# A change to a kernel

A Trainium2 kernel in raw Bass for eight cores. Each change is traced through the code before it is run; then its result is given, and at the end why.

## The inputs

From the reference program:

~~~python
kernel_name = 'mk_macaron_d1_jaxref_1024_02a5f0'
def setup_inputs(seed: int = 0):
    np.random.seed(seed)
    _w = jnp.asarray
    def _L0_attn_setup():
        import jax, jax.numpy as jnp
        import numpy as np
        D_MODEL = 1024
        N_HEADS = 16
        HEAD_DIM = D_MODEL // N_HEADS
        key = jax.random.key(seed)
        ks = jax.random.split(key, 9)
        B, T = (2, 2048)
        s = 1.0 / np.sqrt(D_MODEL)
        x = jax.random.normal(ks[0], (B, T, D_MODEL), dtype=jnp.float32)
        Wq = jax.random.uniform(ks[1], (D_MODEL, D_MODEL), jnp.float32, -s, s)
        bq = jax.random.uniform(ks[2], (D_MODEL,), jnp.float32, -s, s)
        Wk = jax.random.uniform(ks[3], (D_MODEL, D_MODEL), jnp.float32, -s, s)
        bk = jax.random.uniform(ks[4], (D_MODEL,), jnp.float32, -s, s)
        Wv = jax.random.uniform(ks[5], (D_MODEL, D_MODEL), jnp.float32, -s, s)
        bv = jax.random.uniform(ks[6], (D_MODEL,), jnp.float32, -s, s)
        Wp = jax.random.uniform(ks[7], (D_MODEL, D_MODEL), jnp.float32, -s, s)
        bp = jax.random.uniform(ks[8], (D_MODEL,), jnp.float32, -s, s)
        return {'x': x, 'Wq': Wq, 'bq': bq, 'Wk': Wk, 'bk': bk, 'Wv': Wv, 'bv': bv, 'Wp': Wp, 'bp': bp}
    _L0_attn_in = _L0_attn_setup()
    def _L0_ffn_setup():
        import jax, jax.numpy as jnp
        import numpy as np
        E = 8
        K = 2
        D = 1024
        B, N = (4, 4096)
        DC = 512
        key = jax.random.key(seed)
        ks = jax.random.split(key, 6)
        x = jax.random.normal(ks[0], (B, N, D), jnp.float32)
        cond = jax.random.normal(ks[1], (B, N, DC), jnp.float32)
        mask = jnp.ones((B, N), jnp.float32)
        W_shared = jax.random.normal(ks[2], (D, D), jnp.float32) * 0.02
        W_expert = jax.random.normal(ks[3], (D, D), jnp.float32) * 0.02
        W_gate = jax.random.normal(ks[4], (D, E - 1), jnp.float32) * 0.02
        bias = jnp.zeros((D,), jnp.float32)
        return dict(x=x, cond=cond, mask=mask, W_shared=W_shared, W_expert=W_expert, W_gate=W_gate, bias=bias)
    _L0_ffn_in = _L0_ffn_setup()
    _d = {
        "L0_attn_x": _L0_attn_in["x"],
        "L0_attn_Wq": _L0_attn_in["Wq"],
        "L0_attn_bq": _L0_attn_in["bq"],
        "L0_attn_Wk": _L0_attn_in["Wk"],
        "L0_attn_bk": _L0_attn_in["bk"],
        "L0_attn_Wv": _L0_attn_in["Wv"],
        "L0_attn_bv": _L0_attn_in["bv"],
        "L0_attn_Wp": _L0_attn_in["Wp"],
        "L0_attn_bp": _L0_attn_in["bp"],
        "L0_ffn_cond": _L0_ffn_in["cond"],
        "L0_ffn_mask": _L0_ffn_in["mask"],
        "L0_ffn_W_shared": _L0_ffn_in["W_shared"],
        "L0_ffn_W_expert": _L0_ffn_in["W_expert"],
        "L0_ffn_W_gate": _L0_ffn_in["W_gate"],
        "L0_ffn_bias": _L0_ffn_in["bias"],
    }
    _x0 = _d["L0_attn_x"]
    _d["L0_attn_x"] = jax.random.normal(jax.random.fold_in(jax.random.key(seed), 1), (16, 2048, 1024), dtype=_x0.dtype)
    del _x0
    return _d
~~~

## The kernel

This version passes the check below. Parts that the changes do not touch are left out, as marked.

~~~python
import contextlib
import numpy as np
import concourse.bass as bass
import concourse.mybir as mybir
from concourse.bass_utils import run_bass_kernel_spmd
F32 = mybir.dt.float32
BF16 = mybir.dt.bfloat16
AF = mybir.ActivationFunctionType
ALU = mybir.AluOpType
AX = mybir.AxisListType
D = 1024
SEQ = 2048
NSEQ = 2
NCHUNK = 8
NTILE = 32
DCN = 8
HPN = 8
EPS = 1e-5
SCALE = 0.125
BOUND = -0.55 * SCALE
NXA = 6
NXC = 8
NXN = 4
NQK = 4
NST = 6
QUADS_HP = 20
NQUAD = NSEQ * HPN * QUADS_HP
def quad(k):
    hpg, r = divmod(k, QUADS_HP)
    s, hp = divmod(hpg, HPN)
    c = 0
    while r >= 2 * (c + 1):
        r -= 2 * (c + 1)
        c += 1
    return s, hp, c, 2 * r, hpg * 4 + c
def is_first(k):
    return quad(k)[3] == 0
def is_end(k):
    s, hp, c, j, u = quad(k)
    return j == 4 * c + 2
def is_diag(k):
    s, hp, c, j, u = quad(k)
    return j >= 4 * c
def k_off(c, j):
    return max(0, j - 4 * c) * 128
def ffn_order(l, i):
    out = []
    for t in range(4):
        for h in range(2):
            out.append(("f", l, 4 * i + t, h))
        if t:
            out.append(("sx", l, 4 * i + t - 1))
    out.append(("sx", l, 4 * i + 3))
    return out
def qkv_order(i):
    return ([("q", i, hp) for hp in range(HPN)] + [("k", i, hp) for hp in range(HPN)]
            + [("v", 4 * i + t, h) for t in range(4) for h in range(2)])
def a_order():
    parts = [[], []]
    o = parts[0]
# ... lines 61 to 84 left out
    for i in range(1, 9):
        if i == 5:
            o = parts[1]
        x = qkv_order(i - 1)
        aux = {k: [] for k in range(24)}
        if i < 8:
            aux[1].append(("r", 1, i))
            for t in range(4):
                aux[2 + t].append(("a", 1, 4 * i + t))
                aux[6 + t].append(("t", 1, 4 * i + t))
        if i < 7:
            for t in range(4):
                aux[4 + t].append(("ld", 4 * i + 4 + t))
                aux[8 + t].append(("st", 4 * i + 4 + t))
                aux[13 + t].append(("a", 0, 4 * i + 4 + t))
                aux[16 + t].append(("t", 0, 4 * i + 4 + t))
            aux[12].append(("r", 0, i + 1))
            aux[20].append(("ga", 0, i + 1))
            aux[22].append(("gb", 0, i + 1))
        for k, e in enumerate(x):
# ... lines 105 to 109 left out
            if k == 9:
                o.append(("n", 0, i - 1))
            if k == 17:
                o.append(("n", 1, i - 1))
        if i in (4, 8):
            o += [("b1", i // 4 - 1), ("b2", i // 4 - 1)]
        if i < 7:
            o += ffn_order(0, i + 1)
    return parts
def c_order():
    parts = [[], []]
    for i in range(9):
        o = parts[0] if i < 4 else parts[1]
        if i < 8:
            if i in (0, 4):
                o += [("ol", i)] + [("xl", 4 * i + t) for t in range(4)]
            for t in range(4):
                for h in range(2):
                    o.append(("p", 4 * i + t, h))
                    if i and t + h == 1:
                        o.append(("gb" if t else "ga", 1, i - 1))
            if i not in (3, 7):
                o += [("ol", i + 1)]
        rest = [("r", 2, i)] + [("a", 2, 4 * i + t) for t in range(4)] if i < 8 else []
        trs = [("t", 2, 4 * i + t) for t in range(4)] if i < 8 else []
        if i == 8:
            o += [("ga", 1, 7), ("gb", 1, 7)]
        if i:
            for e in ffn_order(1, i - 1):
                o.append(e)
                if e[0] == "f" and rest:
                    o.append(rest.pop(0))
        o += rest + trs
        if i < 7 and i + 1 != 4:
            o += [("xl", 4 * i + 4 + t) for t in range(4)]
    return parts
HEAVY = ("q", "k", "v", "f", "p")
def merge(quads, other, lead, tail):
    out = []
    weight = sum(e[0] in HEAVY for e in other)
    n, done, pos = len(quads) - tail, 0, 0
    while pos < len(other) and done < lead:
        done += other[pos][0] in HEAVY
        out.append(other[pos])
        pos += 1
    base = done
    for m, k in enumerate(quads):
        out.append(("qd", k))
        if k and is_end(k - 1):
            out.append(("oe", quad(k - 1)[4]))
        if k >= 3 and is_end(k - 3):
            out.append(("os", quad(k - 3)[4]))
        if k % QUADS_HP == 1 and (k // QUADS_HP + 1) % HPN:
            out.append(("al", k // QUADS_HP + 1))
        want = min(weight, base + (weight - base) * (m + 1) / n)
        while pos < len(other) and (done < want or other[pos][0] not in HEAVY):
            if other[pos][0] in HEAVY and done + 0.5 > want:
                break
            done += other[pos][0] in HEAVY
            out.append(other[pos])
            pos += 1
        if is_diag(k):
            out.append(("mk", k))
        if k and is_end(k - 1):
            out.append(("bc", quad(k - 1)[4]))
        if pos == len(other) and k // QUADS_HP == HPN - 1 and ("al", HPN) not in out:
            out.append(("al", HPN))
    assert pos == len(other)
    return out
def make_order():
    a0, a1 = a_order()
    c0, c1 = c_order()
    half = NQUAD // 2
    o = a0 + [("al", 0)]
    o += merge(range(half), a1, 6, 12)
    o += merge(range(half, NQUAD), c0, 0, 2)
    last = quad(NQUAD - 1)[4]
    o += [("qd", NQUAD), ("oe", last), ("bc", last), ("os", last)]
    return o + c1
ORDER = make_order()
SHARED = {}
# ... lines 191 to 194 left out
XNUSE = {}
# ... lines 196 to 198 left out
XNENTRY = {v: k for k, v in XNUSE.items()}
def qk_n(i, hp, is_k):
    return 16 * i + 8 * is_k + hp
def build_program():
    nc = bass.Bass("TRN2", target_bir_lowering=False)
    x_in = nc.dram_tensor("x", [NSEQ * SEQ, D], F32, kind="ExternalInput").ap()
    out = nc.dram_tensor("out", [NSEQ * SEQ, D], F32, kind="ExternalOutput").ap()
    wts = nc.dram_tensor("wts", [D, D], F32, kind="ExternalInput").ap()
    wte = nc.dram_tensor("wte", [D, D], F32, kind="ExternalInput").ap()
    wtq = nc.dram_tensor("wtq", [D, D], F32, kind="ExternalInput").ap()
    wtk = nc.dram_tensor("wtk", [D, D], F32, kind="ExternalInput").ap()
    wtv = nc.dram_tensor("wtv", [D, D], F32, kind="ExternalInput").ap()
    wtp = nc.dram_tensor("wtp", [D, D], F32, kind="ExternalInput").ap()
    wg = nc.dram_tensor("wg", [D, 7], F32, kind="ExternalInput").ap()
    b_q = nc.dram_tensor("b_q", [1, D], F32, kind="ExternalInput").ap()
    b_k = nc.dram_tensor("b_k", [1, D], F32, kind="ExternalInput").ap()
    b_v = nc.dram_tensor("b_v", [1, D], F32, kind="ExternalInput").ap()
    b_p = nc.dram_tensor("b_p", [1, D], F32, kind="ExternalInput").ap()
    b_f = nc.dram_tensor("b_f", [1, D], F32, kind="ExternalInput").ap()
    x1d = nc.dram_tensor("x1d", [NTILE, 128, D], F32, kind="Internal").ap()
    qd = nc.dram_tensor("qd", [NSEQ, HPN, 128, SEQ], BF16, kind="Internal").ap()
    kd = nc.dram_tensor("kd", [NSEQ, HPN, 128, SEQ], BF16, kind="Internal").ap()
    vd = nc.dram_tensor("vd", [NSEQ, 16, 128, D], BF16, kind="Internal").ap()
    od = nc.dram_tensor("od", [NSEQ, 4, HPN, 128, 512], BF16, kind="Internal").ap()
    with contextlib.ExitStack() as st:
        def sb(name, shape, dt):
            return st.enter_context(nc.sbuf_tensor(name, shape, dt))
        def sem(name):
            return st.enter_context(nc.semaphore(name))
        WF = sb("WF", [128, DCN, D], BF16)
        WP = sb("WP", [128, DCN, D], BF16)
        WQKV = sb("WQKV", [128, 3, DCN, D], BF16)
        WGT = sb("WGT", [128, DCN, 7], BF16)
        WGS = sb("WGS", [128, DCN, 7], F32)
        BQ = sb("BQ", [128, DCN], F32)
        BK = sb("BK", [128, DCN], F32)
        BV = sb("BV", [128, D], BF16)
        BP = sb("BP", [128, D], BF16)
        BF = sb("BF", [128, D], BF16)
        TRI = sb("TRI", [128, 128], BF16)
        IDE = sb("IDE", [128, 128], BF16)
        ONES = sb("ONES", [128, 128], BF16)
        SEL = sb("SEL", [128, 2, 128], BF16)
        BD = sb("BD", [128, 2, 32], BF16)
        ATT = sb("ATT", [128, 2, 3 * SEQ], BF16)
        PT = sb("PT", [128, 2, 4, 512], BF16)
        OS = sb("OS", [128, 2, 512], F32)
        DSB = sb("DSB", [128, 2, 512], BF16)
        LNR = sb("LNR", [128, 512], F32)
        RR = sb("RR", [128, 2, 512], F32)
        OTT = sb("OTT", [128, 2, 512], BF16)
        XC = sb("XC", [128, NXA, D], F32)
        XN = sb("XN", [128, NXN, D], BF16)
        XT1 = sb("XT1", [128, DCN, 512], BF16)
        XT2 = sb("XT2", [128, 2, DCN, 512], BF16)
        QKS = sb("QKS", [128, NQK, 512], BF16)
        SQ = sb("SQ", [128, 8, 512], BF16)
        VST = sb("VST", [128, 2, D], BF16)
        BNS = sb("BNS", [128, 2, 12], F32)
        MV = sb("MV", [128, 3, 2, 4, 2], F32)
        LV = sb("LV", [128, 3, 4], F32)
        RS = sb("RS", [128, 3, 2, 4], F32)
        GM = sb("GM", [128, 4], F32)
        GD = sb("GD", [128, 4, 8], F32)
        GE = sb("GE", [128, 4, 8], F32)
        G8 = sb("G8", [128, 4, 8], F32)
        GT = sb("GT", [128, 4], F32)
        GR = sb("GR", [128, 4], F32)
        GW = sb("GW", [128, 4, 2], F32)
        GG = sb("GG", [128, 4], F32)
        NQN = sb("NQN", [128, 2, 4], F32)
        NM = sb("NM", [128, 2], F32)
        NV = sb("NV", [128, 1], F32)
        DG = sb("DG", [128, 128], BF16)
        MB = sb("MB", [128, NSEQ, 4, 2], F32)
        PS = st.enter_context(nc.psum_tensor("PS", [128, 8, 512], F32))
        S_BANK, O_BANK, D_BANK, SH_BANK = 0, 4, 5, 6
        OTC = WQKV[:, 0, :, :].rearrange("p c (b f) -> p b c f", b=2)
        XCC = WQKV[:, 1:3, :, :].bitcast(F32).rearrange("p a c f -> p (a c) f").rearrange(
            "p (n m) f -> p n (m f)", n=NXC)
        STG = ATT[:, :, :].bitcast(F32).rearrange("p a f -> p (a f)").rearrange("p (n f) -> p n f", n=NST)
        BST = XT2[:, :, :, :].bitcast(F32).rearrange("p a c f -> p (a c f)").rearrange("p (n f) -> p n f", n=4)
        def xtile(l, n):
            return XC[:, n % NXA, :] if l < 2 else XCC[:, n % NXC, :]
        def sbank(e):
            return PS[:, SH_BANK + SHARED[e][0], :]
# ... lines 285 to 293 left out
        d_v = [sem("d_v%d" % i) for i in range(2)]
        d_al = [sem("d_al%d" % i) for i in range(2)]
        d_os = [sem("d_os%d" % i) for i in range(2)]
        d_ol = [sem("d_ol%d" % i) for i in range(2)]
# ... lines 298 to 300 left out
        p_pv = sem("p_values")
# ... lines 302 to 305 left out
        v_mk = sem("v_mask")
# ... lines 307 to 312 left out
        a_ex = sem("a_exp")
# ... lines 314 to 317 left out
        def filled(e, entry):
            b, m = SHARED[entry]
            e.wait_ge(p_sh[b], m + 1)
        def read_out(e, entry):
            b, m = SHARED[entry]
            e.wait_ge(r_sh[b], m + 1)
        def was_filled(instr, entry):
            instr.then_inc(p_sh[SHARED[entry][0]], 1)
        def was_read(instr, entry):
            instr.then_inc(r_sh[SHARED[entry][0]], 1)
        def diag_units(k):
            full, r = divmod(k, QUADS_HP)
            n = 16 * full
            for kk in range(k - r, k):
                n += 2 * is_diag(kk)
            return n
        def gpsimd_program(e):
            n = 0
            def const(instr):
                nonlocal n
                instr.then_inc(g_c, 1)
                n += 1
                e.wait_ge(g_c, n)
            const(e.memset(TRI[:, :], 0.0))
            const(e.affine_select(out=TRI[:, :], in_=TRI[:, :], compare_op=ALU.is_gt,
                                  fill=1.0, base=0, pattern=[[-1, 128]], channel_multiplier=1))
            const(e.memset(IDE[:, :], 0.0))
            const(e.affine_select(out=IDE[:, :], in_=IDE[:, :], compare_op=ALU.not_equal,
                                  fill=1.0, base=0, pattern=[[-1, 128]], channel_multiplier=1))
            const(e.memset(ONES[:, :], 1.0))
            const(e.memset(SEL[:, :, :], 0.0))
            const(e.memset(SEL[0:64, 0, 0:64], 1.0 / 32))
            const(e.memset(SEL[64:128, 0, 64:128], 1.0 / 32))
            const(e.memset(SEL[0:32, 1, 0:64], 1.0 / 32))
            const(e.memset(SEL[64:96, 1, 64:128], 1.0 / 32))
            const(e.memset(BD[:, :, :], 0.0))
            for b in range(2):
                const(e.memset(BD[0:64, b, 2 * b:2 * b + 1], 1.0))
                const(e.memset(BD[64:128, b, 2 * b + 1:2 * b + 2], 1.0))
            const(e.memset(GE[:, :, :], 0.0))
            assert n == G_CONST
            done = 0
            for en in ORDER:
                if en[0] == "a" and en[1] != 1:
                    l, m = en[1], en[2]
                    e.wait_ge(v_c, V_CONST)
                    e.wait_ge(v_a[l], m + 1)
                    x = xtile(l, m)
                    e.tensor_tensor(x, x, BF[:, :], ALU.add).then_inc(g_b[l], 1)
                elif en[0] == "xl":
                    m = en[1]
                    e.wait_ge(d_xc[m % NXC], 16 * (m // NXC + 1))
                    x = xtile(2, m)
                    e.tensor_tensor(x, x, BP[:, :], ALU.add).then_inc(g_b[1], 1)
                elif en[0] in ("q", "k"):
                    m = qk_n(en[1], en[2], en[0] == "k")
                    read_out(e, en)
                    if m >= 8:
                        filled(e, ("n", (m // 8 - 1) % 2, (m // 8 - 1) // 2))
                    q = QKS[:, m % NQK, :]
                    e.tensor_tensor(SQ[:, m % 8, :], q, q, ALU.mult).then_inc(g_sq, 1)
                elif en[0] == "bc":
                    u = en[1]
                    e.wait_ge(a_rc, u + 1)
                    e.wait_ge(v_oe, u + 1)
                    if u >= 2:
                        e.wait_ge(d_os[u % 2], 16 * (u // 2))
                    e.tensor_tensor(OTT[:, u % 2, :], OS[:, u % 2, :], RR[:, u % 2, :],
                                    ALU.mult).then_inc(g_ot, 1)
        G_CONST = 16
        V_CONST = 3
        def sync_program(e):
# ... lines 390 to 396 left out
            for en in ORDER:
# ... lines 398 to 433 left out
                elif en[0] == "v" and en[2] == 1:
# ... lines 435 to 437 left out
                    e.dma_start(out=vd[m // 16, m % 16], in_=VST[:, m % 2, :]).then_inc(d_v[m % 2], 16)
                elif en[0] == "al":
                    hpg = en[1]
                    s, hp = divmod(hpg, HPN)
                    if hp == 0:
                        last = qk_n(4 * s + 3, HPN - 1, 1)
                        for b in range(NQK):
                            e.wait_ge(d_qk[b], 16 * ((last - b) // NQK + 1))
                        for b in range(2):
                            e.wait_ge(d_v[b], 16 * 8 * (s + 1))
                    if hpg == 0:
                        e.wait_ge(a_wc, 32)
                    if hpg >= 2:
                        e.wait_ge(p_pv, QUADS_HP * (hpg - 1))
                    a = ATT[:, hpg % 2, :]
                    e.dma_start(out=a[:, 0:SEQ], in_=qd[s, hp]).then_inc(d_al[hpg % 2], 16)
                    e.dma_start(out=a[:, SEQ:2 * SEQ], in_=kd[s, hp]).then_inc(d_al[hpg % 2], 16)
                    e.dma_start(out=a[:, 2 * SEQ:3 * SEQ].rearrange("p (j f) -> p j f", j=16),
                                in_=vd[s, :, :, hp * 128:(hp + 1) * 128].rearrange(
                                    "j p f -> p j f")).then_inc(d_al[hpg % 2], 16)
                elif en[0] == "os":
                    u = en[1]
                    hpg, c = divmod(u, 4)
                    s, hp = divmod(hpg, HPN)
                    e.wait_ge(g_ot, u + 1)
                    e.dma_start(out=od[s, c, hp], in_=OTT[:, u % 2, :]).then_inc(d_os[u % 2], 16)
                elif en[0] == "ol":
                    i = en[1]
                    s, c = divmod(i, 4)
                    u = (s * HPN + HPN - 1) * 4 + c
# ... lines 468 to 472 left out
                    e.dma_start(out=OTC[:, i % 2, :, :],
                                in_=od[s, c].rearrange("h p f -> p h f")).then_inc(d_ol[i % 2], 16)
# ... lines 475 to 483 left out
        def tensor_program(e):
            e.wait_ge(g_c, G_CONST)
            e.wait_ge(v_c, V_CONST)
            def bank_free(en):
                b, m = SHARED[en]
                if m:
                    e.wait_ge(r_sh[b], m)
            def scores(k):
                s, hp, c, j, u = quad(k)
                a = ATT[:, (s * HPN + hp) % 2, :]
                if k % QUADS_HP == 0:
                    hpg = s * HPN + hp
                    e.wait_ge(d_al[hpg % 2], 48 * (hpg // 2 + 1))
                for m in range(2):
                    off = k_off(c, j + m)
                    if k:
                        e.wait_ge(a_ex, 2 * (k - 1) + m + 1)
                    for h in range(2):
                        i = e.matmul(PS[:, S_BANK + 2 * m + h, off:512],
                                     a[64 * h:64 * h + 64, SEQ + (j + m) * 128:SEQ + (j + m + 1) * 128],
                                     a[64 * h:64 * h + 64, c * 512 + off:(c + 1) * 512],
                                     start=True, stop=True)
                    i.then_inc(p_qk, 1)
            def values(k):
                s, hp, c, j, u = quad(k)
                end = 4 * c + 3
                a = ATT[:, (s * HPN + hp) % 2, :]
                e.wait_ge(a_ex, 2 * k + 2)
                if is_diag(k):
                    e.wait_ge(v_mk, diag_units(k) + 2)
                if j == 0 and u:
                    e.wait_ge(v_oe, u)
                for m in range(2):
                    off = k_off(c, j + m)
                    v = 2 * SEQ + (j + m) * 128
                    for h in range(2):
                        e.matmul(PS[64 * h:64 * h + 64, O_BANK, off:512],
                                 a[:, v + 64 * h:v + 64 * h + 64], PT[:, k % 2, 2 * m + h, off:512],
                                 start=(j + m == 0), stop=(j + m == end))
                for m in range(2):
                    off = k_off(c, j + m)
                    for h in range(2):
                        g = 2 * h + (m if c else 0)
                        i = e.matmul(PS[32 * g:32 * g + 32, D_BANK, off:512], ONES[:, 0:32],
                                     PT[:, k % 2, 2 * m + h, off:512],
                                     start=(j == 0 and (m == 0 or c > 0)),
                                     stop=(j + m >= end - (1 if c else 0)))
                i.then_inc(p_pv, 1)
            for en in ORDER:
                kind = en[0]
                if kind == "qd":
# ... lines 535 to 537 left out
                    if k:
                        values(k - 1)
# ... lines 540 to 608 left out
                elif kind == "bc":
# ... lines 610 to 612 left out
                    was_filled(e.matmul(sbank(en), SEL[:, 0 if u % 4 else 1, :], DSB[:, u % 2, :],
# ... lines 614 to 626 left out
        def vector_program(e):
            nch = 0
            def step(instr):
                nonlocal nch
                instr.then_inc(v_ch, 1)
                nch += 1
                e.wait_ge(v_ch, nch)
            def stats(l, n):
                i, t = divmod(n, 4)
                x = xtile(l, n)
                e.bn_stats(BNS[:, n % 2, 0:6], x[:, 0:512])
                step(e.bn_stats(BNS[:, n % 2, 6:12], x[:, 512:1024]))
                e.bn_aggr(MV[:, l, i % 2, t, :], BNS[:, n % 2, :]).then_inc(v_s[l], 1)
# ... lines 640 to 645 left out
            for en in ORDER:
# ... lines 647 to 728 left out
                elif kind == "n":
                    w, i = en[1], en[2]
                    filled(e, en)
                    was_read(e.reduce_max(NQN[:, w, i % 4:i % 4 + 1], sbank(en), axis=AX.X), en)
                elif kind == "b1":
                    read_out(e, ("n", 1, 4 * en[1] + 3))
                    step(e.tensor_reduce(NM[:, :], NQN[:, :, :], axis=AX.X, op=ALU.max))
                    step(e.tensor_scalar(NV[:, :], NM[:, 0:1], NM[:, 1:2], BOUND, ALU.add, ALU.mult))
                    e.tensor_scalar(DG[:, :], IDE[:, :], NV[:, 0:1], None, ALU.mult).then_inc(v_dg, 1)
                elif kind == "b2":
                    s = en[1]
                    filled(e, en)
                    i = e.tensor_reduce(MB[:, s, :, :],
# ... lines 742 to 744 left out
                elif kind == "mk":
                    k = en[1]
                    s, hp, c, j, u = quad(k)
                    for m in range(2):
                        off = k_off(c, j + m)
                        e.wait_ge(a_ex, 2 * k + m + 1)
                        p = PT[:, k % 2, 2 * m:2 * m + 2, off:off + 128]
                        e.tensor_tensor(p, p, TRI[:, :].unsqueeze(1).broadcast_to([128, 2, 128]),
                                        ALU.mult).then_inc(v_mk, 1)
                elif kind == "oe":
                    u = en[1]
                    k = (u // 4) * QUADS_HP + (2, 6, 12, 20)[u % 4]
                    e.wait_ge(p_pv, k)
# ... lines 758 to 771 left out
        def scalar_program(e):
            nch = 0
            for en in ORDER:
# ... lines 775 to 792 left out
                elif kind == "qd" and en[1] < NQUAD:
                    k = en[1]
                    s, hp, c, j, u = quad(k)
                    if k == 0 or k == NQUAD // 2:
                        read_out(e, ("b2", s))
                    for m in range(2):
                        off = k_off(c, j + m)
                        e.wait_ge(p_qk, 2 * k + m + 1)
                        if k >= 2:
                            e.wait_ge(p_pv, k - 1)
                        e.activation(PT[:, k % 2, 2 * m:2 * m + 2, off:512],
                                     PS[:, S_BANK + 2 * m:S_BANK + 2 * m + 2, off:512], AF.Exp,
                                     bias=MB[:, s, hp % 4, hp // 4:hp // 4 + 1], scale=SCALE).then_inc(a_ex, 1)
# ... lines 806 to 815 left out
        EPSC = EPS
# ... lines 817 to 823 left out
_NC_CACHE = {}
def _get_nc():
    if "nc" not in _NC_CACHE:
        _NC_CACHE["nc"] = build_program()
    return _NC_CACHE["nc"]
# ... lines 829 to 848 left out
    return np.concatenate(outs, axis=0)
def kernel(**inputs):
    return run_sharded(inputs["L0_attn_x"], inputs)
~~~

## The check

Each version is built for the chip and then run in the instruction-level simulator with its race detector on. The run must end, and the outputs must be finite and agree with the reference within bounds. A version can fail by a data race, a semaphore race, a deadlock, NaN or inf, wrong values, a read of memory that it has not written, or a refusal by the build. The simulator fills memory that was never written with NaN and refuses most reads of bytes that still belong to an earlier tile.

## Change 1, to the kernel above

~~~diff
--- before.py
+++ after.py
@@ -23,24 +23,20 @@
 NXN = 4
 NQK = 4
 NST = 6
-QUADS_HP = 20
-NQUAD = NSEQ * HPN * QUADS_HP
-def quad(k):
-    hpg, r = divmod(k, QUADS_HP)
-    s, hp = divmod(hpg, HPN)
-    c = 0
-    while r >= 2 * (c + 1):
-        r -= 2 * (c + 1)
-        c += 1
-    return s, hp, c, 2 * r, hpg * 4 + c
-def is_first(k):
-    return quad(k)[3] == 0
+QUADS = [(i // 4, i % 4, hp, j, i * HPN + hp) for i in range(NCHUNK) for hp in range(HPN)
+         for j in range(0, 4 * (i % 4) + 4, 2)]
+NQUAD = len(QUADS)
+NUNIT = NCHUNK * HPN
+START = [0] * (NUNIT + 1)
+DIAG = [0] * (NQUAD + 1)
+for _k, _q in enumerate(QUADS):
+    START[_q[4] + 1] = _k + 1
+    DIAG[_k + 1] = DIAG[_k] + 2 * (_q[3] >= 4 * _q[1])
+LAG = 2
 def is_end(k):
-    s, hp, c, j, u = quad(k)
-    return j == 4 * c + 2
+    return 0 <= k < NQUAD and k + 1 == START[QUADS[k][4] + 1]
 def is_diag(k):
-    s, hp, c, j, u = quad(k)
-    return j >= 4 * c
+    return 0 <= k < NQUAD and DIAG[k + 1] > DIAG[k]
 def k_off(c, j):
     return max(0, j - 4 * c) * 128
 def ffn_order(l, i):
@@ -56,8 +52,7 @@
     return ([("q", i, hp) for hp in range(HPN)] + [("k", i, hp) for hp in range(HPN)]
             + [("v", 4 * i + t, h) for t in range(4) for h in range(2)])
 def a_order():
-    parts = [[], []]
-    o = parts[0]
+    o = []
     o += [("ld", n) for n in range(4)]
     o += [("wl", j) for j in range(NST)]
     o += [("st", n) for n in range(4)] + [("r", 0, 0)] + [("a", 0, n) for n in range(4)]
@@ -82,110 +77,128 @@
         if e[0] == "f":
             j = cast.pop(0)
             o += [("wc", j), ("wl", j + NST)]
-    for i in range(1, 9):
-        if i == 5:
-            o = parts[1]
-        x = qkv_order(i - 1)
+    for i in range(NCHUNK):
         aux = {k: [] for k in range(24)}
-        if i < 8:
-            aux[1].append(("r", 1, i))
+        if i < 7:
+            aux[1].append(("r", 1, i + 1))
             for t in range(4):
-                aux[2 + t].append(("a", 1, 4 * i + t))
-                aux[6 + t].append(("t", 1, 4 * i + t))
-        if i < 7:
+                aux[2 + t].append(("a", 1, 4 * i + 4 + t))
+                aux[6 + t].append(("t", 1, 4 * i + 4 + t))
+        if i < 6:
             for t in range(4):
-                aux[4 + t].append(("ld", 4 * i + 4 + t))
-                aux[8 + t].append(("st", 4 * i + 4 + t))
-                aux[13 + t].append(("a", 0, 4 * i + 4 + t))
-                aux[16 + t].append(("t", 0, 4 * i + 4 + t))
-            aux[12].append(("r", 0, i + 1))
-            aux[20].append(("ga", 0, i + 1))
-            aux[22].append(("gb", 0, i + 1))
-        for k, e in enumerate(x):
+                aux[4 + t].append(("ld", 4 * i + 8 + t))
+                aux[8 + t].append(("st", 4 * i + 8 + t))
+                aux[13 + t].append(("a", 0, 4 * i + 8 + t))
+                aux[16 + t].append(("t", 0, 4 * i + 8 + t))
+            aux[12].append(("r", 0, i + 2))
+            aux[20].append(("ga", 0, i + 2))
+            aux[22].append(("gb", 0, i + 2))
+        for k, e in enumerate(qkv_order(i)):
             o.append(e)
             if cast:
                 j = cast.pop(0)
                 o += [("wc", j), ("wl", j + NST)]
             o += aux[k]
             if k == 9:
-                o.append(("n", 0, i - 1))
+                o.append(("n", 0, i))
             if k == 17:
-                o.append(("n", 1, i - 1))
-        if i in (4, 8):
-            o += [("b1", i // 4 - 1), ("b2", i // 4 - 1)]
+                o.append(("n", 1, i))
+            if k == 19:
+                o.append(("b1", i))
+            if k == 21:
+                o.append(("b2", i))
+        if i < 6:
+            o += ffn_order(0, i + 2)
+    return o
+def c_order():
+    o = []
+    for i in range(NCHUNK):
+        before, after = [], []
+        if i == 0:
+            o += [("xl", t) for t in range(4)]
+        if i:
+            f = ffn_order(1, i - 1)
+            half = len(f) // 2 if i == 7 else 0
+            before, after = f[:half], f[half:]
+            if i == 7:
+                before = [("ga", 1, 6), ("gb", 1, 6)] + before
+        if i in (0, 7):
+            o += [("ol", i)]
+        o += before
+        for t in range(4):
+            for h in range(2):
+                o.append(("p", 4 * i + t, h))
+                if 0 < i < 7 and t + h == 1:
+                    o.append(("gb" if t else "ga", 1, i - 1))
+        if i < 6:
+            o += [("ol", i + 1)]
+        rest = [("r", 2, i)] + [("a", 2, 4 * i + t) for t in range(4)]
+        for e in after:
+            o.append(e)
+            if e[0] == "f" and rest:
+                o.append(rest.pop(0))
+        o += rest + [("t", 2, 4 * i + t) for t in range(4)]
         if i < 7:
-            o += ffn_order(0, i + 1)
-    return parts
-def c_order():
-    parts = [[], []]
-    for i in range(9):
-        o = parts[0] if i < 4 else parts[1]
-        if i < 8:
-            if i in (0, 4):
-                o += [("ol", i)] + [("xl", 4 * i + t) for t in range(4)]
-            for t in range(4):
-                for h in range(2):
-                    o.append(("p", 4 * i + t, h))
-                    if i and t + h == 1:
-                        o.append(("gb" if t else "ga", 1, i - 1))
-            if i not in (3, 7):
-                o += [("ol", i + 1)]
-        rest = [("r", 2, i)] + [("a", 2, 4 * i + t) for t in range(4)] if i < 8 else []
-        trs = [("t", 2, 4 * i + t) for t in range(4)] if i < 8 else []
-        if i == 8:
-            o += [("ga", 1, 7), ("gb", 1, 7)]
-        if i:
-            for e in ffn_order(1, i - 1):
-                o.append(e)
-                if e[0] == "f" and rest:
-                    o.append(rest.pop(0))
-        o += rest + trs
-        if i < 7 and i + 1 != 4:
             o += [("xl", 4 * i + 4 + t) for t in range(4)]
-    return parts
+    return o + [("ga", 1, 7), ("gb", 1, 7)] + ffn_order(1, 7)
 HEAVY = ("q", "k", "v", "f", "p")
-def merge(quads, other, lead, tail):
+def make_order():
+    other = a_order() + c_order()
     out = []
-    weight = sum(e[0] in HEAVY for e in other)
-    n, done, pos = len(quads) - tail, 0, 0
-    while pos < len(other) and done < lead:
-        done += other[pos][0] in HEAVY
-        out.append(other[pos])
-        pos += 1
-    base = done
-    for m, k in enumerate(quads):
+    state = {"k": 0, "avail": 0, "acc": 0.0}
+    loads = [0, 1]
+    def step():
+        k = state["k"]
+        state["k"] += 1
         out.append(("qd", k))
-        if k and is_end(k - 1):
-            out.append(("oe", quad(k - 1)[4]))
-        if k >= 3 and is_end(k - 3):
-            out.append(("os", quad(k - 3)[4]))
-        if k % QUADS_HP == 1 and (k // QUADS_HP + 1) % HPN:
-            out.append(("al", k // QUADS_HP + 1))
-        want = min(weight, base + (weight - base) * (m + 1) / n)
-        while pos < len(other) and (done < want or other[pos][0] not in HEAVY):
-            if other[pos][0] in HEAVY and done + 0.5 > want:
-                break
-            done += other[pos][0] in HEAVY
-            out.append(other[pos])
-            pos += 1
-        if is_diag(k):
-            out.append(("mk", k))
-        if k and is_end(k - 1):
-            out.append(("bc", quad(k - 1)[4]))
-        if pos == len(other) and k // QUADS_HP == HPN - 1 and ("al", HPN) not in out:
-            out.append(("al", HPN))
-    assert pos == len(other)
+        v = k - LAG
+        if is_end(v):
+            out.append(("oe", QUADS[v][4]))
+        if is_diag(k - 1):
+            out.append(("mk", k - 1))
+        if is_end(v - 2):
+            out.append(("os", QUADS[v - 2][4]))
+        if START[1] <= v < NQUAD and v == START[QUADS[v][4]]:
+            u = QUADS[v][4] + 1
+            if u < NUNIT and START[u + 1] <= state["avail"]:
+                out.append(("al", u))
+            elif u < NUNIT:
+                loads.append(u)
+        return [("bc", QUADS[v][4])] if is_end(v) else []
+    heavy = [e[0] in HEAVY for e in other]
+    first = other.index(("v", 3, 1))
+    end = len(other) - 1
+    left = 24
+    while left:
+        left -= heavy[end]
+        end -= 1
+    total = sum(heavy[first + 1:end + 1])
+    p = hold = 0
+    late = []
+    for n, e in enumerate(other):
+        if e[0] == "ol":
+            while state["k"] < min(START[HPN * e[1] + HPN] + LAG + 2, NQUAD + LAG + 2):
+                out.extend(step())
+        out.append(e)
+        if e[0] in HEAVY:
+            out.extend(late)
+            late = []
+        if e[0] == "v" and e[1] % 4 == 3 and e[2] == 1:
+            state["avail"] = START[HPN * (e[1] // 4) + HPN]
+            out += [("al", u) for u in loads]
+            loads.clear()
+            hold, state["before"] = 3, START[HPN * (e[1] // 4)]
+        if n > first and heavy[n]:
+            p += 1
+            hold -= 1
+            todo = NQUAD - state["k"]
+            rate = todo / max(1, total - p + 1)
+            state["acc"] = min(state["acc"] + rate, 2.0)
+            while state["acc"] >= 1 and state["k"] < state["avail"] and (
+                    hold <= 0 or state["k"] < state["before"]):
+                state["acc"] -= 1
+                late += step()
     return out
-def make_order():
-    a0, a1 = a_order()
-    c0, c1 = c_order()
-    half = NQUAD // 2
-    o = a0 + [("al", 0)]
-    o += merge(range(half), a1, 6, 12)
-    o += merge(range(half, NQUAD), c0, 0, 2)
-    last = quad(NQUAD - 1)[4]
-    o += [("qd", NQUAD), ("oe", last), ("bc", last), ("os", last)]
-    return o + c1
 ORDER = make_order()
 SHARED = {}
 for _e in ORDER:
@@ -218,8 +231,8 @@
     x1d = nc.dram_tensor("x1d", [NTILE, 128, D], F32, kind="Internal").ap()
     qd = nc.dram_tensor("qd", [NSEQ, HPN, 128, SEQ], BF16, kind="Internal").ap()
     kd = nc.dram_tensor("kd", [NSEQ, HPN, 128, SEQ], BF16, kind="Internal").ap()
-    vd = nc.dram_tensor("vd", [NSEQ, 16, 128, D], BF16, kind="Internal").ap()
-    od = nc.dram_tensor("od", [NSEQ, 4, HPN, 128, 512], BF16, kind="Internal").ap()
+    vd = nc.dram_tensor("vd", [NSEQ, HPN, 128, 16, 128], BF16, kind="Internal").ap()
+    od = nc.dram_tensor("od", [NCHUNK, HPN, 128, 512], BF16, kind="Internal").ap()
     with contextlib.ExitStack() as st:
         def sb(name, shape, dt):
             return st.enter_context(nc.sbuf_tensor(name, shape, dt))
@@ -240,7 +253,7 @@
         ONES = sb("ONES", [128, 128], BF16)
         SEL = sb("SEL", [128, 2, 128], BF16)
         BD = sb("BD", [128, 2, 32], BF16)
-        ATT = sb("ATT", [128, 2, 3 * SEQ], BF16)
+        ATT = sb("ATT", [128, NST * 2 * D], BF16)
         PT = sb("PT", [128, 2, 4, 512], BF16)
         OS = sb("OS", [128, 2, 512], F32)
         DSB = sb("DSB", [128, 2, 512], BF16)
@@ -266,20 +279,34 @@
         GR = sb("GR", [128, 4], F32)
         GW = sb("GW", [128, 4, 2], F32)
         GG = sb("GG", [128, 4], F32)
-        NQN = sb("NQN", [128, 2, 4], F32)
-        NM = sb("NM", [128, 2], F32)
+        NQN = sb("NQN", [128, 2, NCHUNK], F32)
+        NM = sb("NM", [128, 1], F32)
         NV = sb("NV", [128, 1], F32)
         DG = sb("DG", [128, 128], BF16)
-        MB = sb("MB", [128, NSEQ, 4, 2], F32)
+        MB = sb("MB", [128, NCHUNK, 4, 2], F32)
         PS = st.enter_context(nc.psum_tensor("PS", [128, 8, 512], F32))
         S_BANK, O_BANK, D_BANK, SH_BANK = 0, 4, 5, 6
         OTC = WQKV[:, 0, :, :].rearrange("p c (b f) -> p b c f", b=2)
         XCC = WQKV[:, 1:3, :, :].bitcast(F32).rearrange("p a c f -> p (a c) f").rearrange(
             "p (n m) f -> p n (m f)", n=NXC)
-        STG = ATT[:, :, :].bitcast(F32).rearrange("p a f -> p (a f)").rearrange("p (n f) -> p n f", n=NST)
+        STG = ATT[:, :].bitcast(F32).rearrange("p (n f) -> p n f", n=NST)
         BST = XT2[:, :, :, :].bitcast(F32).rearrange("p a c f -> p (a c f)").rearrange("p (n f) -> p n f", n=4)
         def xtile(l, n):
             return XC[:, n % NXA, :] if l < 2 else XCC[:, n % NXC, :]
+        UNIT = 512 + 2 * SEQ
+        def qtile(u):
+            b = u % 2 * UNIT
+            return ATT[:, b:b + 512]
+        def ktile(u):
+            b = u % 2 * UNIT + 512
+            return ATT[:, b:b + SEQ]
+        def vtile(u):
+            b = u % 2 * UNIT + 512 + SEQ
+            return ATT[:, b:b + SEQ]
+        def ptile(k):
+            if k % 3 < 2:
+                return PT[:, k % 3, :, :]
+            return ATT[:, 2 * UNIT:2 * UNIT + 2048].rearrange("p (a f) -> p a f", a=4)
         def sbank(e):
             return PS[:, SH_BANK + SHARED[e][0], :]
         g_c = sem("g_const")
@@ -325,12 +352,6 @@
             instr.then_inc(p_sh[SHARED[entry][0]], 1)
         def was_read(instr, entry):
             instr.then_inc(r_sh[SHARED[entry][0]], 1)
-        def diag_units(k):
-            full, r = divmod(k, QUADS_HP)
-            n = 16 * full
-            for kk in range(k - r, k):
-                n += 2 * is_diag(kk)
-            return n
         def gpsimd_program(e):
             n = 0
             def const(instr):
@@ -435,43 +456,41 @@
                     m = en[1]
                     read_out(e, ("v", m, 0))
                     read_out(e, en)
-                    e.dma_start(out=vd[m // 16, m % 16], in_=VST[:, m % 2, :]).then_inc(d_v[m % 2], 16)
+                    e.dma_start(out=vd[m // 16, :, :, m % 16, :].rearrange("h p f -> p h f"),
+                                in_=VST[:, m % 2, :].rearrange("p (h f) -> p h f", h=HPN)).then_inc(d_v[m % 2], 16)
                 elif en[0] == "al":
-                    hpg = en[1]
-                    s, hp = divmod(hpg, HPN)
+                    u = en[1]
+                    i, hp = divmod(u, HPN)
+                    s, c = divmod(i, 4)
                     if hp == 0:
-                        last = qk_n(4 * s + 3, HPN - 1, 1)
+                        last = qk_n(i, HPN - 1, 1)
                         for b in range(NQK):
                             e.wait_ge(d_qk[b], 16 * ((last - b) // NQK + 1))
                         for b in range(2):
-                            e.wait_ge(d_v[b], 16 * 8 * (s + 1))
-                    if hpg == 0:
+                            e.wait_ge(d_v[b], 16 * 2 * (i + 1))
+                    if u == 0:
                         e.wait_ge(a_wc, 32)
-                    if hpg >= 2:
-                        e.wait_ge(p_pv, QUADS_HP * (hpg - 1))
-                    a = ATT[:, hpg % 2, :]
-                    e.dma_start(out=a[:, 0:SEQ], in_=qd[s, hp]).then_inc(d_al[hpg % 2], 16)
-                    e.dma_start(out=a[:, SEQ:2 * SEQ], in_=kd[s, hp]).then_inc(d_al[hpg % 2], 16)
-                    e.dma_start(out=a[:, 2 * SEQ:3 * SEQ].rearrange("p (j f) -> p j f", j=16),
-                                in_=vd[s, :, :, hp * 128:(hp + 1) * 128].rearrange(
-                                    "j p f -> p j f")).then_inc(d_al[hpg % 2], 16)
+                    if u >= 2:
+                        e.wait_ge(p_pv, START[u - 1])
+                    w = (c + 1) * 512
+                    e.dma_start(out=qtile(u), in_=qd[s, hp, :, c * 512:w]).then_inc(d_al[u % 2], 16)
+                    e.dma_start(out=ktile(u)[:, 0:w], in_=kd[s, hp, :, 0:w]).then_inc(d_al[u % 2], 16)
+                    e.dma_start(out=vtile(u)[:, 0:w].rearrange("p (j f) -> p j f", f=128),
+                                in_=vd[s, hp, :, 0:4 * c + 4, :]).then_inc(d_al[u % 2], 16)
                 elif en[0] == "os":
                     u = en[1]
-                    hpg, c = divmod(u, 4)
-                    s, hp = divmod(hpg, HPN)
                     e.wait_ge(g_ot, u + 1)
-                    e.dma_start(out=od[s, c, hp], in_=OTT[:, u % 2, :]).then_inc(d_os[u % 2], 16)
+                    e.dma_start(out=od[u // HPN, u % HPN], in_=OTT[:, u % 2, :]).then_inc(d_os[u % 2], 16)
                 elif en[0] == "ol":
                     i = en[1]
-                    s, c = divmod(i, 4)
-                    u = (s * HPN + HPN - 1) * 4 + c
+                    u = i * HPN + HPN - 1
                     e.wait_ge(d_os[u % 2], 16 * (u // 2 + 1))
                     e.wait_ge(d_os[(u - 1) % 2], 16 * ((u - 1) // 2 + 1))
                     filled(e, ("v", NTILE - 1, 1))
                     if i >= 2:
                         filled(e, ("p", 4 * (i - 2) + 3, 1))
                     e.dma_start(out=OTC[:, i % 2, :, :],
-                                in_=od[s, c].rearrange("h p f -> p h f")).then_inc(d_ol[i % 2], 16)
+                                in_=od[i].rearrange("h p f -> p h f")).then_inc(d_ol[i % 2], 16)
                 elif en[0] == "xl":
                     m = en[1]
                     filled(e, ("v", NTILE - 1, 1))
@@ -489,43 +508,42 @@
                 if m:
                     e.wait_ge(r_sh[b], m)
             def scores(k):
-                s, hp, c, j, u = quad(k)
-                a = ATT[:, (s * HPN + hp) % 2, :]
-                if k % QUADS_HP == 0:
-                    hpg = s * HPN + hp
-                    e.wait_ge(d_al[hpg % 2], 48 * (hpg // 2 + 1))
+                s, c, hp, j, u = QUADS[k]
+                q, kk = qtile(u), ktile(u)
+                if k == START[u]:
+                    e.wait_ge(d_al[u % 2], 48 * (u // 2 + 1))
                 for m in range(2):
                     off = k_off(c, j + m)
                     if k:
                         e.wait_ge(a_ex, 2 * (k - 1) + m + 1)
                     for h in range(2):
                         i = e.matmul(PS[:, S_BANK + 2 * m + h, off:512],
-                                     a[64 * h:64 * h + 64, SEQ + (j + m) * 128:SEQ + (j + m + 1) * 128],
-                                     a[64 * h:64 * h + 64, c * 512 + off:(c + 1) * 512],
+                                     kk[64 * h:64 * h + 64, (j + m) * 128:(j + m + 1) * 128],
+                                     q[64 * h:64 * h + 64, off:512],
                                      start=True, stop=True)
                     i.then_inc(p_qk, 1)
             def values(k):
-                s, hp, c, j, u = quad(k)
+                s, c, hp, j, u = QUADS[k]
                 end = 4 * c + 3
-                a = ATT[:, (s * HPN + hp) % 2, :]
+                vv = vtile(u)
                 e.wait_ge(a_ex, 2 * k + 2)
                 if is_diag(k):
-                    e.wait_ge(v_mk, diag_units(k) + 2)
+                    e.wait_ge(v_mk, DIAG[k + 1])
                 if j == 0 and u:
                     e.wait_ge(v_oe, u)
                 for m in range(2):
                     off = k_off(c, j + m)
-                    v = 2 * SEQ + (j + m) * 128
+                    v = (j + m) * 128
                     for h in range(2):
                         e.matmul(PS[64 * h:64 * h + 64, O_BANK, off:512],
-                                 a[:, v + 64 * h:v + 64 * h + 64], PT[:, k % 2, 2 * m + h, off:512],
+                                 vv[:, v + 64 * h:v + 64 * h + 64], ptile(k)[:, 2 * m + h, off:512],
                                  start=(j + m == 0), stop=(j + m == end))
                 for m in range(2):
                     off = k_off(c, j + m)
                     for h in range(2):
                         g = 2 * h + (m if c else 0)
                         i = e.matmul(PS[32 * g:32 * g + 32, D_BANK, off:512], ONES[:, 0:32],
-                                     PT[:, k % 2, 2 * m + h, off:512],
+                                     ptile(k)[:, 2 * m + h, off:512],
                                      start=(j == 0 and (m == 0 or c > 0)),
                                      stop=(j + m >= end - (1 if c else 0)))
                 i.then_inc(p_pv, 1)
@@ -535,8 +553,8 @@
                     k = en[1]
                     if k < NQUAD:
                         scores(k)
-                    if k:
-                        values(k - 1)
+                    if LAG <= k < NQUAD + LAG:
+                        values(k - LAG)
                 elif kind == "t":
                     l, n = en[1], en[2]
                     r = XNUSE[("a", l, n)] % NXN
@@ -610,7 +628,7 @@
                     u = en[1]
                     bank_free(en)
                     e.wait_ge(v_oe, u + 1)
-                    was_filled(e.matmul(sbank(en), SEL[:, 0 if u % 4 else 1, :], DSB[:, u % 2, :],
+                    was_filled(e.matmul(sbank(en), SEL[:, 0 if u // HPN % 4 else 1, :], DSB[:, u % 2, :],
                                         start=True, stop=True), en)
                 elif kind == "p":
                     n, h = en[1], en[2]
@@ -729,32 +747,31 @@
                 elif kind == "n":
                     w, i = en[1], en[2]
                     filled(e, en)
-                    was_read(e.reduce_max(NQN[:, w, i % 4:i % 4 + 1], sbank(en), axis=AX.X), en)
+                    was_read(e.reduce_max(NQN[:, w, i:i + 1], sbank(en), axis=AX.X), en)
                 elif kind == "b1":
-                    read_out(e, ("n", 1, 4 * en[1] + 3))
-                    step(e.tensor_reduce(NM[:, :], NQN[:, :, :], axis=AX.X, op=ALU.max))
-                    step(e.tensor_scalar(NV[:, :], NM[:, 0:1], NM[:, 1:2], BOUND, ALU.add, ALU.mult))
+                    i = en[1]
+                    read_out(e, ("n", 1, i))
+                    step(e.tensor_reduce(NM[:, :], NQN[:, 1, i // 4 * 4:i + 1], axis=AX.X, op=ALU.max))
+                    step(e.tensor_scalar(NV[:, :], NQN[:, 0, i:i + 1], NM[:, 0:1], BOUND, ALU.add, ALU.mult))
                     e.tensor_scalar(DG[:, :], IDE[:, :], NV[:, 0:1], None, ALU.mult).then_inc(v_dg, 1)
                 elif kind == "b2":
-                    s = en[1]
                     filled(e, en)
-                    i = e.tensor_reduce(MB[:, s, :, :],
+                    i = e.tensor_reduce(MB[:, en[1], :, :],
                                         sbank(en)[:, 0:128].rearrange("p (a r) -> p a r", r=32)[:, :, 0:4].rearrange(
                                             "p a (b h) -> p a b h", h=2), axis=AX.X, op=ALU.min)
                     was_read(i, en)
                 elif kind == "mk":
                     k = en[1]
-                    s, hp, c, j, u = quad(k)
+                    c, j = QUADS[k][1], QUADS[k][3]
                     for m in range(2):
                         off = k_off(c, j + m)
                         e.wait_ge(a_ex, 2 * k + m + 1)
-                        p = PT[:, k % 2, 2 * m:2 * m + 2, off:off + 128]
+                        p = ptile(k)[:, 2 * m:2 * m + 2, off:off + 128]
                         e.tensor_tensor(p, p, TRI[:, :].unsqueeze(1).broadcast_to([128, 2, 128]),
                                         ALU.mult).then_inc(v_mk, 1)
                 elif kind == "oe":
                     u = en[1]
-                    k = (u // 4) * QUADS_HP + (2, 6, 12, 20)[u % 4]
-                    e.wait_ge(p_pv, k)
+                    e.wait_ge(p_pv, START[u + 1])
                     if u >= 2:
                         e.wait_ge(g_ot, u - 1)
                         filled(e, ("bc", u - 2))
@@ -792,17 +809,17 @@
                     e.activation(GE[:, :, 0:7], GD[:, :, 0:7], AF.Exp).then_inc(a_ge, 1)
                 elif kind == "qd" and en[1] < NQUAD:
                     k = en[1]
-                    s, hp, c, j, u = quad(k)
-                    if k == 0 or k == NQUAD // 2:
-                        read_out(e, ("b2", s))
+                    s, c, hp, j, u = QUADS[k]
+                    if k == START[u // HPN * HPN]:
+                        read_out(e, ("b2", u // HPN))
                     for m in range(2):
                         off = k_off(c, j + m)
                         e.wait_ge(p_qk, 2 * k + m + 1)
-                        if k >= 2:
-                            e.wait_ge(p_pv, k - 1)
-                        e.activation(PT[:, k % 2, 2 * m:2 * m + 2, off:512],
+                        if k > LAG:
+                            e.wait_ge(p_pv, k - LAG)
+                        e.activation(ptile(k)[:, 2 * m:2 * m + 2, off:512],
                                      PS[:, S_BANK + 2 * m:S_BANK + 2 * m + 2, off:512], AF.Exp,
-                                     bias=MB[:, s, hp % 4, hp // 4:hp // 4 + 1], scale=SCALE).then_inc(a_ex, 1)
+                                     bias=MB[:, u // HPN, hp % 4, hp // 4:hp // 4 + 1], scale=SCALE).then_inc(a_ex, 1)
                 elif kind == "bc":
                     u = en[1]
                     filled(e, en)
~~~

### Trace

1. Hunks, in order.
- `QUADS`, `START`, `DIAG`, `LAG = 2` replace `quad`; units now run chunk-major, `u = 8*i + hp`.
- `a_order`/`c_order` become one list; `b1`/`b2` now run once per chunk; chunk 7's projection sits inside `ffn_order(1, 6)`.
- `merge` is replaced by a scheduler using `late`, `hold`, `avail`, `loads`.
- `vd`, `od`, `ATT`, `NQN`, `NM`, `MB` change shape; `qtile`/`ktile`/`vtile`/`ptile` view `ATT` and `PT`.
- Sync: `v`, `al`, `os`, `ol`. Tensor: `scores`, `values`, `SEL` choice. Vector: `n`, `b1`, `b2`, `mk`, `oe`. Scalar: exp.

2. Tables. Each sequence has 8·(2+4+6+8) = 160 quads, so NQUAD = 320. Chunk ends are 16, 48, 96, 160, 176, 208, 256, 320. `START[1]` = 2 and `START[64]` = 320. `DIAG` adds 2 per diagonal quad, matching two `v_mk` increments in `mk`.

3. Views. `UNIT` = 512 + 4096 = 4608, so the third P tile covers 9216 to 11264 of 12288. It overlaps neither unit buffer. It does overlap `STG`: can exp(2) write before the weight casts finish? `al` 0 does `e.wait_ge(a_wc, 32)`, `scores(0)` waits `d_al`, and exp waits `p_qk`. That chain closes it.

4. Can that `a_wc` wait stall sync for ever, since `al` 0 now follows chunk 0? The loop with `j = cast.pop(0)` runs over FFN entries partly left out; chunk 0 offers 24 further pops. If 24 casts remained, the last `wc` would follow `("v", 3, 1)`, but its `wl` comes six casts earlier and lies ahead of `al` in sync's order. The printed order shows no cycle.

5. Reuse of P tiles. exp(k) uses slot k%3, last used by k-3. `if k > LAG: e.wait_ge(p_pv, k - LAG)`: k=3 waits 1, k=4 waits 2, k=319 waits 317, meaning `values(k-3)` is complete. k=0..2 need no wait. `mk(k-1)` is in step k and `values(k-1)` in step k+1, which waits `DIAG[k]`. In a step, tensor does `scores(k)` after exp(k-1), then `values(k-2)`; vector's `oe` for v=k-2 follows. No engine waits on something behind itself here.

6. Unit loads. `al(u)` waits `p_pv` at `START[u-1]`, so units through u-2 are consumed. It is emitted at step `START[u-1]+2`. When unit u-1 has two quads that is the step of `scores(START[u])`, after the `qd`. Is that a cycle? For u=8: `qd` 16 waits for `al(8)`, which waits `p_pv >= 14`, supplied by `values(13)` in step 15. It is earlier in tensor's order. `loads` starts as [0, 1] and flushes when chunk 0 is available; a unit not yet available waits there until its chunk's last `v`. Three DMAs share one semaphore, but only the total 48·(u//2+1) is awaited, and the `p_pv` wait means the previous triple on that parity has landed.

7. DRAM. For chunk i, `last = 16i+15`, giving 4(i+1) stores per `d_qk`, and two `v` stores per parity per chunk: `16 * 2 * (i + 1)`. The load reads `kd` columns 0:w and `vd` blocks 0:4c+4, all stored by then. Later chunks' stores run beside these loads, but their columns and blocks are disjoint. The `vd` write is h p f → p h f against `VST` [128, 8, 128]; the read [128, 4c+4, 128] matches `vtile`.

8. Scheduler: can `late` let a `bc` fall behind its `os` or `oe`? A heavy entry releases at most two steps because `acc` is capped at 2.0. `bc` from step k is flushed at the next heavy entry, while `os` comes at step k+2. With two-quad units, `oe(u+2)` is four steps after `oe(u)`, so `bc(u)` precedes it. Closed for ordinary steps.

9. The `ol` loop emits steps without flushing `late`. When does it run? After `first` there are 216 heavy entries left in phase a and 104 in c before the last 24: total 320, about one step each. By p=32 k is held at 16; by p=64 about 48; by p=128 about 115; by p=216 about 209. `ol` 0 needs 20, `ol` 3 needs 164, `ol` 6 needs 260 with k near 294. None force steps. `ol` 7 needs 324 with k near 320, forcing the tail. A pending `bc` would need step 313 or 321 at the last heavy entry; 321 is barred by `avail` = 320, and 313 would require being far behind although `rate` is `todo` over what remains. The tail gives `oe`/`bc` 63 at 321 and `os` 63 at 323. Closed.

10. `ol(i)` waits for both `d_os` parities at u=8i+7. Each parity is serialised by `e.wait_ge(d_os[u % 2], 16 * (u // 2))` before the next `OTT` write. All eight head pairs are in `od[i]`.

11. Bias. `b2(i)` precedes the chunk's last `v`, hence precedes its first quad; scalar does `read_out(e, ("b2", u // HPN))` at `START[u // HPN * HPN]`. `b1` reduces `NQN[:, 1, i // 4 * 4:i + 1]`, the keys seen so far in that sequence, and adds this chunk's query maximum. Every column is written by an `n` already emitted. q·k is bounded by half the sum of squares, so 0.55 keeps exp bounded; the same bias serves the whole unit and cancels in normalisation. Does `NQN[:, 0, i]` land in time? It is an earlier vector write than the one awaited; the Trainium skill describes this engine's queue as strict FIFO, and the later write's completion semaphore is awaited. The `b2` matmul is left out.

12. Denominators. c=0 fills only groups 0 and 2; the selector is now chosen by `u // HPN % 4`, which is c. The unused `D_BANK` rows at unit 0 must be finite for the product with zero; unit 0 was c=0 before too, and the writes in `oe` are partly left out. Units 1 to 7 find the same initial contents there, and units 32 to 39 only finite stale sums.

13. `c_order`. `ol` occurs once for each i; `xl` 16..19 follows FFN stores of tiles 8..11. For i=7 the six leading entries of `ffn_order(1, 6)` precede the projection, after `ga`/`gb` 6. Tiles 24-27 use XCC slots 0-3 and 28-31 slots 4-7, so the split does not collide. `t` 28..31 still follows all of it. After `a_order`'s reindexing each entry keeps its previous place.

14. Space. Large tiles total 208,896 B and small ones about 3,304 B: 212,200 B against about 212,800 B usable. Padding of the few small tiles is a couple of hundred bytes, and this change adds only about 220. It fits.

15. Weighing. No certain fault emerged. The riskiest access is the third P tile inside `ATT`, closed by `e.wait_ge(a_wc, 32)` and `e.wait_ge(p_pv, k - LAG)`. Residual risk lies in left-out lines of `oe` and `b2`, and in loads running beside interleaved stores to `vd`. The forecast is a pass.

Verdict before the run: it passes the check (chance of passing: 80 in 100).

### Result

The version deadlocked.

~~~text
DeadlockException: Deadlock detected!
simulate(): machine quiescent with 5 timeline(s) still parked — deadlock:
  Core 0: PE waits for SP, SP waits for PL, PL waits for PE.
  Core 0: PE is stuck at I-5874 (EventSemaphore, just before kernel.py:520): d_al0 (Sem143) is 864 and must be >= 912. SP I-17320 (DMACopy, kernel.py:476) would add 16, but comes 3 instructions after I-17317, where SP is stuck; 41 more instructions would add to it.
  Core 0: SP is stuck at I-17317 (EventSemaphore, just before kernel.py:483): g_ot (Sem178) is 33 and must be >= 34. PL I-18413 (TensorTensor, kernel.py:406) would add 1, but comes 5 instructions after I-18408, where PL is stuck; 30 more instructions would add to it.
  Core 0: PL is stuck at I-18408 (EventSemaphore, just before kernel.py:399): p_sh0 (Sem149) is 171 and must be >= 172. PE I-5911 (Matmult, kernel.py:619) would add 1, but comes 37 instructions after I-5874, where PE is stuck; 120 more instructions would add to it.
  Core 0: ACT is stuck at I-15373 (EventSemaphore, just before kernel.py:820): p_scores (Sem153) is 336 and must be >= 337. PE I-5877 (Matmult, kernel.py:520) would add 1, but comes 3 instructions after I-5874, where PE is stuck; 303 more instructions would add to it.
  Core 0: DVE is stuck at I-12640 (EventSemaphore, just before kernel.py:699): p_sh1 (Sem150) is 170 and must be >= 171. PE I-5901 (Matmult, kernel.py:565) would add 1, but comes 27 instructions after I-5874, where PE is stuck; 121 more instructions would add to it.
~~~

## Trying a fix

PE lacks `al` 36 (912 = 48·19), needed by quad 168. SP is at `os` 33, emitted in step 167, ahead of `al` 36 in step 168. Pool's `bc` 33 stands five instructions beyond its wait. Those five fit the Pool branch for `("k", i, 0)`, then `bc` 33: that branch waits `filled` on `("n", 0, i)`, which the order emits only after `("k", i, 1)`. The rate puts this in chunk 6. Step 168 is released after `("k", 6, 1)` and before `n`, so PE waits for Pool through SP, and Pool for PE. The forward wait is old; change 1's close, small unit loads set it off. A repair must put `n` before its Pool waiter. Emitting `("n", 0, i)` after entry 7 does so in every chunk, with all eight query squares already ahead of it. `("n", 1, i)` already precedes its waiter.

~~~diff
--- before.py
+++ after.py
@@ -100,5 +100,5 @@
                 o += [("wc", j), ("wl", j + NST)]
             o += aux[k]
-            if k == 9:
+            if k == 7:
                 o.append(("n", 0, i))
             if k == 17:
~~~

With `n` ahead of `("k", i, 0)`, Pool waits only for entries earlier in the order, so `bc` 33 releases `os` 33 and then `al` 36. The norm matmuls likely wait for exactly the eight query squares, all earlier entries, so no new cycle should arise. Bank numbers follow `ORDER`. The remaining risk is the unrun later part: the forced tail, the projection split in chunk 7, and values or races that the deadlock hid. Chance of passing: 82 in 100.

The patched version passed the check.

The run confirms that moving `("n", 0, i)` ahead of `("k", i, 0)` removes the cycle; the patch cures the fault. It was not run on a chip. "A repair must put `n` before its Pool waiter" is too strong: issuing `al` 36 ahead of `os` 33 would break the cycle too. The wait for eight squares was guessed from left-out lines. Given up are two entries of slack between the last query square and PE's `n`. For u from 2, when unit u-1 has two quads, `al(u)` still lands in the step that consumes it.

## Why change 1 failed

The deciding rule comes from code and message: each engine's program stops at an unmet wait, so a wait for an entry that stands later in the shared order is safe only while nothing between the two, on the supplier's queue, needs, directly or through another engine, work that the waiting engine has behind that wait. Before the change `("al", k // QUADS_HP + 1)` at `k % QUADS_HP == 1` came 19 quads before its use, which kept that gap clear. The Trainium skill's hang page names unsatisfiable waits as a hang cause, so a chip would hang too; not run.

The trace in hindsight. Step 6 went wrong. It noted that behind a two-quad unit `al(u)` lands in "the step of `scores(START[u])`, after the `qd`", then tested only `p_pv`. It never asked what SP must pass first: the `os` of an earlier unit, waiting on Pool. Step 8 checked only that `bc(u)` comes before its `os` and before `oe(u+2)` in ORDER, and step 5's "No engine waits on something behind itself here" covers only its own waits. Step 13's last sentence is also false, though harmless here: `b1` and `b2` moved from the end of each sequence into every chunk.

No step set Pool's printed `filled(e, ("n", (m // 8 - 1) % 2, (m // 8 - 1) // 2))` against `if k == 9:`. In the failing version any `bc` flushed between entry 8 and that `n` is held until PE passes all quads in the gap. The patched version closes the gap and leaves the late loads of step 6 as they were.

To carry over. When a reordering moves a load to the very step that consumes it, list every wait ahead of it on the issuing queue and follow each to its supplier. Include waits for an entry that stands later in the shared order, and check that the consumer's queue does not put that supplier behind the load.
